# A change to a kernel

A Trainium2 kernel in raw Bass. Each change is traced through the code before it is run; then its result is given, and at the end why.

## The inputs

From the reference program:

~~~python
kernel_name = 'mk_gnn_ffn_d1_gnn_r8_20da40'
~~~

The reference program's inputs, by name, type and shape:

~~~text
x: float32 [1250, 512]
src: int32 [20000]
dst: int32 [20000]
edge_weight1: float32 [20000, 1]
L0_gnn_eps: float32 [4]
L0_gnn_We: float32 [4, 1, 512]
L0_gnn_be: float32 [4, 512]
L0_gnn_W1: float32 [4, 512, 512]
L0_gnn_b1: float32 [4, 512]
L0_gnn_gamma: float32 [4, 512]
L0_gnn_beta: float32 [4, 512]
L0_gnn_W2: float32 [4, 512, 512]
L0_gnn_b2: float32 [4, 512]
L0_ffn_gate_w: float32 [64, 512]
L0_ffn_w1: float32 [64, 512, 256]
L0_ffn_w3: float32 [64, 512, 256]
L0_ffn_w2: float32 [64, 256, 512]
L0_ffn_sw1: float32 [512, 512]
L0_ffn_sw3: float32 [512, 512]
L0_ffn_sw2: float32 [512, 512]
~~~

## The kernel

This version passes the check below. Parts that the changes do not touch are left out, as marked.

~~~python
import concourse.bass as bass
from concourse import mybir
from contextlib import ExitStack
F32, BF16 = mybir.dt.float32, mybir.dt.bfloat16
I32, U32 = mybir.dt.int32, mybir.dt.uint32
ALU = mybir.AluOpType
ACT = mybir.ActivationFunctionType
AX = mybir.AxisListType
P = 128
N, D, E, L = 1250, 512, 20000, 4
NT = -(-N // P)
NP = NT * P
LAST = N - (NT - 1) * P
KC = D // P
EP = 125
EC = E // EP
BN_EPS = LN_EPS = 1e-5
HB = NT // 2
HALF_MAX = (E - 1) // P + 1 + HB - 1
MAIN = [-(-E * HB * P // N // P) + HB // 2 + 1 + 3, -(-E * (N - HB * P) // N // P) + HB // 2 + 3]
MT = sum(MAIN)
RING = 8
assert MT % RING == 0
PARTS = [0, P, 3 * P, 6 * P, NP]
PRE = 2 * RING
BODY = 2 * KC * RING
assert PRE + BODY <= MAIN[1]
OVER = [HALF_MAX - m for m in MAIN]
OV0 = [MT + RING, MT + RING + OVER[0]]
COLS = MT + RING + sum(OVER)
B_AT = 1024
FULL = -(-E // P)
RROWS = FULL + 1
PADP = 32
PADS = RROWS * P - E
assert PADS % PADP == 0
NX, KX, HX = 64, 2, 256
CAP = 1024
SCALE = 2.5
XOVER = (N * KX - 1) // P
XT = NX + XOVER
XC = HX // P
WR = 4
EARLY = 4
REC = 4
class Chain:
    def __init__(self, engine, sem):
        self.engine, self.sem, self.base, self.n = engine, sem, 0, 0
    def __call__(self, instruction):
        self.mark(instruction)
        self.wait()
    def mark(self, instruction):
        instruction.then_inc(self.sem, 1)
        self.n += 1
    def count(self):
        return self.base + self.n
    def wait(self):
        self.engine.wait_ge(self.sem, self.count())
    def enter(self, i, per):
        self.before, self.per = self.base + self.n, per
        self.base, self.n = self.before + i * per, 0
    def leave(self, rounds):
        assert self.n == self.per, (self.n, self.per)
        self.base, self.n = self.before + rounds * self.per, 0
def at_least(engine, sem, value):
    if not isinstance(value, int) or value > 0:
        engine.wait_ge(sem, value)
def build(nc, x, src, dst, ew, eps, We, be, W1, b1, gamma, beta, W2, b2,
          gate_w, xw1, xw3, xw2, sw1, sw3, sw2, out, scratch):
    xb_dram, rec_dram, xn_dram, tok_dram, y_dram = scratch
    with ExitStack() as ctx:
        def sb(name, shape, dt=F32):
            return ctx.enter_context(nc.sbuf_tensor(name, shape, dt))
        def sem(name):
            return ctx.enter_context(nc.semaphore(name))
# ... lines 76 to 103 left out
        srcE, ewE, slotF, slotT, slotI, recE, memb, cumu = inside(
            turned, [(EP, (EC,), t) for t in (I32, F32, F32, F32, U32)]
            + [(EP, (EC, REC), F32), (EP, (NT + 1, EC), F32), (EP, (NT, EC), F32)])
        vrow, brow, tmpc, padrec = inside(
            hidden_, [(P, (COLS,), F32)] * 3 + [(PADP, (PADS // PADP, REC), F32)])
        dstE, buckI, buckE = inside(rows, [(EP, (EC + 1,), t) for t in (I32, I32, F32)])
        lg, both, run, pos, slotm, oh0 = inside(
# ... lines 111 to 131 left out
        TS = sb("TS", [P, NT])
        Dd = sb("Dd", [P, NT + 1])
        DD = sb("DD", [P, NT])
        bankI = sb("bankI", [P, COLS], I32)
        NCH = -(-COLS // P)
        rowsel = sb("rowsel", [P, NCH], U32)
# ... lines 138 to 140 left out
        ccol = sb("ccol", [P, NCH, NT])
        idxT = sb("idxT", [P, COLS], U32)
        wT = sb("wT", [P, COLS])
        dloc = sb("dloc", [P, COLS])
        rec4 = sb("rec4", [EP, 4, REC])
        idx4 = sb("idx4", [EP, 4], U32)
# ... lines 147 to 189 left out
        tokT = sb("tokT", [P, XT], I32)
        ztab = sb("ztab", [P, XT], I32)
        sgm = sb("sgm", [P, NT, KX])
        gden = sb("gden", [P, NT])
        gate = sb("gate", [P, KX, NT])
        eovF = sb("eovF", [P, XOVER])
        eovI = sb("eovI", [P, XOVER], I32)
        nov = sb("nov", [P, 1], I32)
        shsig = sb("shsig", [P, 2, 320])
        w13 = sb("w13", [P, WR, KC, 2, HX])
        w2e = sb("w2e", [P, WR, XC, D])
        icur = sb("icur", [P, WR], I32)
        xe = ring[:, 0:WR, :]
        ps = ctx.enter_context(nc.psum_tensor("ps", [P, 8, D], F32))
        s_idle = sem("idle")
        s_const = sem("constants")
        s_colid = sem("column_numbers")
        s_zro = sem("zero_bf16")
        s_ldx = sem("x_loaded")
        s_ldd = sem("destinations_loaded")
        s_lde = sem("edges_loaded")
        s_padm = sem("pad_records_made")
        s_rec = sem("records_made")
        s_recw = sem("records_stored")
        s_slot = sem("slots_known")
        s_rot = sem("row_totals_known")
        s_cntp = sem("counts_summed")
        s_uns = sem("order_known")
        s_rsel = sem("row_numbers_ready")
        s_pc = sem("pool_constants")
        s_c4 = sem("pool_copies")
        s_gen = sem("dve_slots_chain")
        s_scat = sem("records_scattered")
        s_rowg = sem("record_rows_gathered")
        s_plane = sem("record_planes_turned")
        s_idx = sem("sources_ready")
        s_tab = sem("tile_tables_ready")
        s_dve = sem("dve_chain")
        s_act = sem("act_chain")
        s_res = sem("residual_added")
        s_ln = sem("layernorm_sums")
        s_lnq = sem("layernorm_roots")
        s_lwe = sem("We_loaded")
        s_lw1 = sem("W1_loaded")
        s_lw2 = sem("W2_b2_loaded")
        s_lbe = sem("be_loaded")
        s_ldv = sem("vectors_loaded")
        s_vt = sem("vectors_turned")
        s_vec = sem("layer_vectors_ready")
        s_sg = sem("staged")
        s_st = sem("x_be_stored")
        s_first = sem("first_indices")
        s_g = [sem(f"gathered{k}") for k in range(RING)]
        s_y = sem("messages_summed")
        s_m = sem("messages_ready")
        s_free = sem("ring_slots_free")
        s_zero = sem("acc_zeroed")
        s_hin = sem("aggregate_read")
        s_tr = sem("bank_filled")
        s_ra = sem("bank_read_by_act")
        s_rd = sem("bank_read_by_dve")
        s_var = sem("bn_variance")
        s_root = sem("bn_root")
        s_bn = sem("bn_ready")
        s_gt = sem("hidden_ready")
        s_xs = sem("x_relu")
        s_og = [sem(f"over_gathered{h}") for h in range(2)]
        s_oi = [sem(f"over_index{h}") for h in range(2)]
        s_oy = [sem(f"over_summed{h}") for h in range(2)]
        s_om = [sem(f"over_message{h}") for h in range(2)]
        s_ou = [sem(f"over_used{h}") for h in range(2)]
        s_gw = sem("gate_loaded")
        s_gt4 = sem("gate_turned")
# ... lines 263 to 312 left out
        def hold(engine, s, value):
            engine.wait_ge(s, value)
            engine.sem_inc(s_idle, 1)
        def halves(l):
            return [(h, sum(MAIN[:h]), MAIN[h] // RING, MAIN[h] % RING) for h in range(2)]
        block = ctx.enter_context(nc.Block())
        @block.sync
        def _(sp):
            xr = x[0:(NT - 1) * P, :].rearrange("(t p) d -> p t d", p=P)
            sp.dma_start(dstE[:, 0:EC], dst.rearrange("(p c) -> p c", p=EP)).then_inc(s_ldd, 16)
            sp.wait_ge(s_const, 1)
            sp.dma_start(dstE[0:EP - 1, EC:EC + 1], dst.rearrange("(p c) -> p c", p=EP)[1:EP, 0:1],
                         allow_slow_non_contiguous=True).then_inc(s_ldd, 16)
            sp.dma_start(srcE[:, :], src.rearrange("(p c) -> p c", p=EP)).then_inc(s_lde, 16)
            sp.dma_start(ewE[:, :], ew.rearrange("(p c) o -> p (c o)", p=EP)).then_inc(s_lde, 16)
            sp.wait_ge(s_const, 2)
            sp.dma_start(hin[:, 0:NT - 1, :], xr).then_inc(s_ldx, 16)
            sp.dma_start(hin[0:LAST, NT - 1, :], x[(NT - 1) * P:N, :]).then_inc(s_ldx, 16)
# ... lines 331 to 344 left out
            def load_expert(e, k, done):
                sp.dma_start(w13[:, k, :, 0, :], xw1[bass.ds(e, 1), :, :].rearrange("o (p k) n -> (o p) k n", k=KC)).then_inc(done, 16)
                sp.dma_start(w13[:, k, :, 1, :], xw3[bass.ds(e, 1), :, :].rearrange("o (p k) n -> (o p) k n", k=KC)).then_inc(done, 16)
                sp.dma_start(w2e[:, k, :, :], xw2[bass.ds(e, 1), :, :].rearrange("o (p k) n -> (o p) k n", k=XC)).then_inc(done, 16)
            sp.wait_ge(s_rot, 1)
            with sp.Fori(0, L) as l:
# ... lines 351 to 354 left out
                for t in range(NT):
                    hold(sp, s_sg, l * NT + t + 1)
                    sp.dma_start(xb_dram[t * P:(t + 1) * P, :], hin[:, t, :]).then_inc(s_st, 16)
                hold(sp, s_rd, 10 + l * NT)
                sp.dma_start(w2s[:, :, :], W2[bass.ds(l, 1), :, :].rearrange("o (k p) n -> p (o k) n", p=P)).then_inc(s_lw2, 16)
                sp.dma_start(b2b[:, :], b2[bass.ds(l, 1), :].rearrange("o d -> (o d)").partition_broadcast(P)).then_inc(s_lw2, 16)
# ... lines 361 to 365 left out
            sp.dma_start(xres[0:LAST, NT - 1, :], x[(NT - 1) * P:N, :]).then_inc(s_ldx, 16)
            sp.wait_ge(s_rd, 10 + L * NT)
            sp.dma_start(w1s[:, :, :], sw1.rearrange("(p k) n -> p k n", k=KC)).then_inc(s_swl, 16)
            sp.dma_start(w3s[:, :, :], sw3.rearrange("(p k) n -> p k n", k=KC)).then_inc(s_swl, 16)
# ... lines 370 to 380 left out
            def store_y(j, k):
                at_least(sp, s_yc, j + 1)
                sp.dma_start(y_dram[bass.ds(j * P, P), :], ysb[:, k, :]).then_inc(s_ys[k], 16)
            def expert_traffic(j, k):
                sp.wait_ge(s_g2, j - WR + 1)
                load_expert(j, k, s_w[k])
                if not isinstance(j, int) or j > WR:
                    store_y(j - WR - 1, (k - 1) % WR)
# ... lines 389 to 399 left out
                def traffic(o):
                    at_least(sp, s_va, o * 3)
                    e = sp.value_load(eovI[0:1, bass.ds(o, 1)], min_val=0, max_val=NX - 1)
                    load_expert(e, 0, s_vw)
                    sp.wait_ge(s_va, o * 3 + 3)
                    sp.dma_start(y_dram[bass.ds((o + NX) * P, P), :], ysb[:, 0, :]).then_inc(s_vs, 16)
# ... lines 406 to 412 left out
            sp.wait_ge(s_out, 16 * NT)
        @block.gpsimd
        def _(pool):
            nc.gpsimd.memset(dstE[:, EC:EC + 1], 1 << 20).then_inc(s_const, 1)
            nc.gpsimd.memset(hin[:, NT - 1, :], 0.0).then_inc(s_const, 1)
            nc.gpsimd.memset(padrec[:, :, :], 0.0).then_inc(s_pc, 1)
            nc.gpsimd.memset(recE[:, :, 3], 0.0).then_inc(s_rec, 1)
            nc.gpsimd.memset(ones[:, :], 1.0).then_inc(s_pc, 1)
            nc.gpsimd.memset(ident[:, :], 0.0).then_inc(s_pc, 1)
            pool.wait_ge(s_pc, 3)
            nc.gpsimd.memset(padrec[:, :, 1], 65536.0).then_inc(s_padm, 1)
            nc.gpsimd.iota(colid[:, :], [[P, NCH]], base=0, channel_multiplier=1,
                           allow_small_or_imprecise_dtypes=True).then_inc(s_colid, 1)
            nc.gpsimd.affine_select(out=below[:, :], in_=ones[:, :], compare_op=ALU.is_gt, fill=0.0, base=0,
                                    pattern=[[1, P]], channel_multiplier=-1).then_inc(s_const, 1)
            nc.gpsimd.affine_select(out=ident[:, :], in_=ident[:, :], compare_op=ALU.not_equal, fill=1.0, base=0,
                                    pattern=[[-1, P]], channel_multiplier=1).then_inc(s_const, 1)
            nc.gpsimd.iota(lane[:, :], [[1, P]], base=0, channel_multiplier=0,
                           allow_small_or_imprecise_dtypes=True).then_inc(s_const, 1)
            for a, n, v in ((0, MAIN[0], 0), (MAIN[0], MAIN[1], B_AT), (MT, RING, 0),
                            (OV0[0], OVER[0], MAIN[0]), (OV0[1], OVER[1], B_AT + MAIN[1])):
                nc.gpsimd.iota(vrow[:, a:a + n], [[1, n]], base=v, channel_multiplier=0,
                               allow_small_or_imprecise_dtypes=True).then_inc(s_const, 1)
            nc.gpsimd.affine_select(out=valid[:, :], in_=ones[:, 0:1], compare_op=ALU.is_gt, fill=0.0, base=LAST,
                                    pattern=[[0, 1]], channel_multiplier=-1).then_inc(s_const, 1)
            nc.gpsimd.iota(tokid[:, :], [[P, NT]], base=0, channel_multiplier=1).then_inc(s_const, 1)
            pool.wait_ge(s_uns, 1)
            pool.wait_ge(s_recw, 32)
            recs = rec_dram.rearrange("r (e c) -> (r e) c", c=REC)
            unsorted = pool.value_load(unsI[0:1, 0:1], min_val=0, max_val=E)
            def scatter(i):
                nc.gpsimd.tensor_copy(rec4[:, :, :], recE[:, bass.ds(i * 4, 4), :]).then_inc(s_c4, 1)
                nc.gpsimd.tensor_copy(idx4[:, :], slotI[:, bass.ds(i * 4, 4)]).then_inc(s_c4, 1)
                hold(pool, s_c4, i * 2 + 2)
                for k in range(4):
                    pool.indirect_dma_start(recs, bass.IndirectOffsetOnAxis(ap=idx4[:, k:k + 1], axis=0),
                                            rec4[:, k, :], None).then_inc(s_scat, 16)
            with pool.If(unsorted > 0):
                pool.wait_ge(s_slot, 1)
                scatter(0)
                with pool.Fori(1, EC // 4) as i:
                    hold(pool, s_scat, 64 * i)
                    scatter(i)
                pool.wait_ge(s_scat, 64 * (EC // 4))
            pool.wait_ge(s_rsel, 1)
            for c in range(NCH):
                n = min(P, COLS - c * P)
                pool.indirect_dma_start(ring[0:n, c, :], None, rec_dram,
                                        bass.IndirectOffsetOnAxis(ap=rowsel[0:n, c:c + 1], axis=0)).then_inc(s_rowg, 16)
            needed = [pool.value_load(flagI[0:1, h:h + 1], min_val=0, max_val=HALF_MAX) for h in range(2)]
            with pool.Fori(0, L) as l:
                hold(pool, s_st, (l + 1) * NT * 16)
                def gather(t, k):
                    hold(pool, s_free, l * MT + t + 1)
                    pool.indirect_dma_start(ring[:, k, :], None, xb_dram,
                                            bass.IndirectOffsetOnAxis(ap=cur[:, k:k + 1], axis=0)).then_inc(s_g[k], 16)
                for h, first, groups, rest in halves(l):
                    with pool.Fori(0, groups) as g:
                        for k in range(RING):
                            gather(first + g * RING + k, (first + k) % RING)
                    for k in range(rest):
                        gather(first + groups * RING + k, (first + k) % RING)
                    with pool.If(needed[h] > MAIN[h]):
                        with pool.Fori(0, OVER[h]) as o:
                            hold(pool, s_ou[h], l * OVER[h] + o + 1)
                            nc.gpsimd.tensor_copy(ovi[:, :], idxT[:, bass.ds(o + OV0[h], 1)]).then_inc(s_oi[h], 1)
                            hold(pool, s_oi[h], l * OVER[h] + o + 1)
                            pool.indirect_dma_start(ovx[:, :], None, xb_dram,
                                                    bass.IndirectOffsetOnAxis(ap=ovi[:, :], axis=0)).then_inc(s_og[h], 16)
            pool.wait_ge(s_const, 12)
            pool.wait_ge(s_ztw, 16)
            pool.wait_ge(s_tabx, 1)
            for k in range(KX):
                for t in range(NT):
                    n = min(P, N - t * P)
                    pool.indirect_dma_start(tok_dram, bass.IndirectOffsetOnAxis(ap=tabx[0:n, k, t:t + 1], axis=0),
                                            tokid[0:n, t:t + 1], None).then_inc(s_scx, 16)
            pool.wait_ge(s_tok, 16)
            pool.wait_ge(s_xnw, 16 * NT)
            def tokens(g, k):
                if not isinstance(g, int):
                    hold(pool, s_tx, (g - 1) * WR + k + 1)
                nc.gpsimd.tensor_copy(icur[:, k:k + 1], tokT[:, bass.ds(g * WR + k, 1)]).then_inc(s_ic, 1)
                hold(pool, s_ic, g * WR + k + 1)
                pool.indirect_dma_start(xe[:, k, :], None, xn_dram,
                                        bass.IndirectOffsetOnAxis(ap=icur[:, k:k + 1], axis=0)).then_inc(s_xg[k], 16)
            for k in range(WR):
# ... lines 500 to 505 left out
            with pool.If(over > 0):
                pool.wait_ge(s_tx, NX)
                def over_tokens(o):
                    if not isinstance(o, int):
                        hold(pool, s_vp, o * 4)
                    nc.gpsimd.tensor_copy(icur[:, 0:1], tokT[:, bass.ds(o + NX, 1)]).then_inc(s_vi, 1)
                    hold(pool, s_vi, o + 1)
                    pool.indirect_dma_start(xe[:, 0, :], None, xn_dram,
                                            bass.IndirectOffsetOnAxis(ap=icur[:, 0:1], axis=0)).then_inc(s_vg, 16)
                over_tokens(0)
# ... lines 516 to 521 left out
            for u in range(KX * NT):
                at_least(pool, s_fa2, u - RING + 1)
                n = min(P, N - u // KX * P)
                pool.indirect_dma_start(ring[0:n, u % RING, :], None, y_dram,
                                        bass.IndirectOffsetOnAxis(ap=slotx[0:n, u % KX, u // KX:u // KX + 1], axis=0)
                                        ).then_inc(s_yg[u % RING], 16)
        @block.scalar
        def _(act):
# ... lines 530 to 545 left out
            act.wait_ge(s_first, 1)
            act.sem_inc(s_free, RING)
            act.sem_inc(s_xs, NT)
            with act.Fori(0, L) as l:
                def message(t, k):
                    act.wait_ge(s_y, (l * MT + t + 1) * 2)
                    nc.scalar.activation(ring[:, k, :], ring[:, k, :], ACT.Relu).then_inc(s_m, 1)
                    nc.scalar.copy(cur[:, k:k + 1], idxT[:, bass.ds(t + RING, 1)]).then_inc(s_m, 1)
                def turned_in(t, bank):
                    act.wait_ge(s_tr, l * 36 + (t if t < HB else t - HB + 13) + 1)
                    nc.scalar.copy(hinT[:, :, t * P:(t + 1) * P],
                                   ps[:, bank, :].rearrange("p (k n) -> p k n", k=KC)).then_inc(s_ra, 1)
                def product(h, q, c, bank):
                    act.wait_ge(s_tr, l * 36 + h * 13 + HB + q * KC + c + 1)
                    nc.scalar.activation(h1T[:, c, bass.ds(q * 320 + h * HB * P, 320)], ps[:, bank, 0:320], ACT.Identity,
                                         bias=vec[:, 0, c:c + 1]).then_inc(s_ra, 1)
                with act.Fori(0, MAIN[0] // RING) as g:
# ... lines 563 to 566 left out
                def overflow(h):
                    with act.If(needed[h] > MAIN[h]):
                        with act.Fori(0, OVER[h]) as o:
                            act.wait_ge(s_oy[h], (l * OVER[h] + o + 1) * 2)
                            nc.scalar.activation(ovx[:, :], ovx[:, :], ACT.Relu).then_inc(s_om[h], 1)
                overflow(0)
                hold(act, s_vec, l + 1)
                for t in range(PRE):
                    message(MAIN[0] + t, (MAIN[0] + t) % RING)
                    if t % RING == RING - 1:
                        for b in range(3) if t < RING else range(3, HB):
                            turned_in(b, 5 + b % 3)
                with act.Fori(0, 2) as q:
# ... lines 580 to 585 left out
                overflow(1)
                for b in range(HB):
                    turned_in(HB + b, 5 + (13 + b) % 3)
                for q in range(2):
                    for c in range(KC):
                        product(1, q, c, 5 + (13 + HB + q * KC + c) % 3)
                act.wait_ge(s_var, 1 + l + 1)
                nc.scalar.activation(bsq[:, :], bve[:, :], ACT.Sqrt).then_inc(s_root, 1)
# ... lines 594 to 615 left out
            def turned(j, k):
                act.wait_ge(s_tx, j + 1)
                at_least(act, s_g1, j - 1)
                nc.scalar.copy(xeT[:, k % 2, :, :].rearrange("p k n -> p (k n)"), ps[:, k % 2, :]).then_inc(s_xt, 1)
            def sigmoid(j, k):
                act.wait_ge(s_g1, j + 1)
                at_least(act, s_hh, j - 1)
                nc.scalar.activation(sg[:, k % 2, :], ps[:, 2 + k % 2, 0:HX], ACT.Sigmoid).then_inc(s_sig, 1)
            def result(j, k, turn):
                act.wait_ge(s_g2, j + 1)
                at_least(act, s_ys[k], turn * 16)
                nc.scalar.copy(ysb[:, k, :], ps[:, 6 + k % 2, :]).then_inc(s_yc, 1)
            def step(g, k):
                j = g * WR + k
                static = isinstance(j, int)
                if not static or j < NX:
                    sigmoid(j, k)
                if not static or j + 1 < NX:
                    turned(j + 1, (k + 1) % WR)
                if not static or j >= 1:
                    result(j - 1, (k - 1) % WR, g + (k - 1) // WR)
            turned(0, 0)
            for k in range(WR):
                step(0, k)
            with act.Fori(1, NX // WR - 1) as g:
                for k in range(WR):
                    step(g, k)
            for k in range(WR + 1):
                step(NX // WR - 1 + k // WR, k % WR)
            act.wait_ge(s_xrt, 1)
            over = act.value_load(nov[0:1, 0:1], min_val=0, max_val=XOVER)
            with act.If(over > 0):
                act.wait_ge(s_ys[0], 16 * (NX // WR))
                def over_act(o):
                    act.wait_ge(s_vp, o * 4 + 1)
                    nc.scalar.copy(xeT[:, 0, :, :].rearrange("p k n -> p (k n)"), ps[:, 0, :]).then_inc(s_va, 1)
                    act.wait_ge(s_vp, o * 4 + 2)
                    nc.scalar.activation(sg[:, 0, :], ps[:, 2, 0:HX], ACT.Sigmoid).then_inc(s_va, 1)
                    act.wait_ge(s_vp, o * 4 + 4)
                    at_least(act, s_vs, o * 16)
                    nc.scalar.copy(ysb[:, 0, :], ps[:, 6, :]).then_inc(s_va, 1)
                over_act(0)
                with act.Fori(1, XOVER) as o:
                    over_act(o)
        @block.vector
        def _(dve):
            chain = Chain(dve, s_dve)
            V = nc.vector
            def rsqrt_step():
                chain(V.reciprocal(t1[:, :], t1[:, :]))
                chain(V.tensor_tensor(t2[:, :], t1[:, :], t1[:, :], ALU.mult))
                chain(V.tensor_tensor(t2[:, :], t2[:, :], t0[:, :], ALU.mult))
                chain(V.tensor_scalar(t2[:, :], t2[:, :], -0.5, 1.5, ALU.mult, ALU.add))
                chain(V.tensor_tensor(t1[:, :], t1[:, :], t2[:, :], ALU.mult))
            dve.sem_inc(s_hin, 1)
            dve.sem_inc(s_var, 1)
            V.memset(zeros_h[:, :], 0.0).then_inc(s_zro, 1)
            V.memset(ztab[:, :], 0).then_inc(s_ztab, 1)
            chain(V.memset(zrow[:, :], 0.0))
            dve.wait_ge(s_colid, 1)
            chain(V.tensor_copy(vcol[:, :], colid[:, :]))
            shift = 0
            for a, v in ((MAIN[0], B_AT), (MT, 0), (OV0[0], MAIN[0]), (OV0[1], B_AT + MAIN[1])):
                chain(V.tensor_scalar(tcol[:, :], colid[:, :], float(a), float(v - a - shift), ALU.is_ge, ALU.mult))
                chain(V.tensor_tensor(vcol[:, :], vcol[:, :], tcol[:, :], ALU.add))
                shift = v - a
            dve.wait_ge(s_ldd, 32)
            chain(V.tensor_scalar(buckI[:, :], dstE[:, :], 7, None, ALU.arith_shift_right))
            chain(V.tensor_copy(buckE[:, :], buckI[:, :]))
            for b in range(NT):
                chain.mark(V.tensor_scalar(memb[:, b, :], buckE[:, 0:EC], float(b), None, ALU.is_equal))
            chain(V.tensor_tensor(memb[:, NT, :], buckE[:, 0:EC], buckE[:, 1:EC + 1], ALU.is_gt))
            V.tensor_reduce(rowtot[:, :], memb[:, :, :], AX.X, ALU.add).then_inc(s_rot, 1)
            dve.wait_ge(s_cntp, 2)
            chain(V.tensor_copy(cnt[:, :], ps[:, 1, 0:NT + 1]))
            V.tensor_copy(unsI[:, :], cnt[0:1, NT:NT + 1]).then_inc(s_uns, 1)
            chain(V.tensor_tensor_scan(upto[:, :], cnt[:, 0:NT], zrow[:, 0:NT], 0.0, ALU.add, ALU.add))
            chain(V.tensor_tensor(start[:, :], upto[:, :], cnt[:, 0:NT], ALU.subtract))
            chain.mark(V.tensor_copy(rowI[:, 0, :], start[:, :]))
            chain(V.tensor_scalar(rowI[:, 1, :], upto[:, :], -1.0, None, ALU.add))
            chain(V.tensor_scalar(rowI[:, :, :], rowI[:, :, :], 7, None, ALU.arith_shift_right))
            chain(V.tensor_copy(row01[:, :, :], rowI[:, :, :]))
            chain(V.scalar_tensor_tensor(tiles[:, :], row01[:, 1, :], 1.0, row01[:, 0, :], ALU.add, ALU.subtract))
            for h in range(2):
                s = slice(h * HB, (h + 1) * HB)
                chain(V.tensor_tensor_scan(TS[:, s], tiles[:, s], zrow[:, 0:HB], float(h * B_AT), ALU.add, ALU.add))
            chain.mark(V.tensor_scalar(flagI[0:1, 0:1], TS[0:1, HB - 1:HB], 0.0, None, ALU.add))
            chain(V.tensor_scalar(flagI[0:1, 1:2], TS[0:1, NT - 1:NT], float(-B_AT), None, ALU.add))
            chain.mark(V.memset(Dd[:, 0:1], 0.0))
            chain(V.tensor_tensor(TS[:, :], TS[:, :], tiles[:, :], ALU.subtract))
            chain(V.tensor_tensor(Dd[:, 1:NT + 1], row01[:, 0, :], TS[:, :], ALU.subtract))
            chain(V.tensor_tensor(DD[:, :], Dd[:, 1:NT + 1], Dd[:, 0:NT], ALU.subtract))
            cols = [P, NCH, NT]
            chain(V.tensor_tensor(ccol[:, :, :], vcol[:, :].unsqueeze(2).broadcast_to(cols),
                                  TS[:, :].unsqueeze(1).broadcast_to(cols), ALU.is_ge))
            chain(V.tensor_tensor(ccol[:, :, :], ccol[:, :, :], DD[:, :].unsqueeze(1).broadcast_to(cols), ALU.mult))
            chain(V.tensor_reduce(tcol[:, :], ccol[:, :, :], AX.X, ALU.add))
            chain(V.tensor_tensor(tcol[:, :], tcol[:, :], vcol[:, :], ALU.add))
            V.tensor_scalar(rowsel[:, :], tcol[:, :], float(FULL), None, ALU.min).then_inc(s_rsel, 1)
            needed = [dve.value_load(flagI[0:1, h:h + 1], min_val=0, max_val=HALF_MAX) for h in range(2)]
            unsorted = dve.value_load(unsI[0:1, 0:1], min_val=0, max_val=E)
            with dve.If(unsorted > 0):
                slots = Chain(dve, s_gen)
                slots(V.tensor_tensor(prior[:, :], ps[0:EP, 0, 0:NT], start[0:EP, :], ALU.add))
                for b in range(NT):
                    slots(V.tensor_tensor_scan(cumu[:, b, :], memb[:, b, :], zrow[0:EP, :], 0.0, ALU.add, ALU.add))
                    slots(V.tensor_scalar(slotT[:, :], cumu[:, b, :], prior[:, b:b + 1], -1.0, ALU.add, ALU.add))
                    slots(V.tensor_tensor(slotT[:, :], slotT[:, :], memb[:, b, :], ALU.mult))
                    if b == 0:
                        slots(V.tensor_copy(slotF[:, :], slotT[:, :]))
                    else:
                        slots(V.tensor_tensor(slotF[:, :], slotF[:, :], slotT[:, :], ALU.add))
                V.tensor_copy(slotI[:, :], slotF[:, :]).then_inc(s_slot, 1)
            dve.wait_ge(s_ldx, 48)
            for t in range(NT):
                chain.mark(V.bn_stats(st[:, t, :], hin[:, t, :]))
            chain.wait()
            for t in range(NT):
                chain.mark(V.bn_aggr(mv[:, t, :], st[:, t, :]))
            chain.wait()
            V.tensor_scalar(t0[:, :], mv[:, :, 1], LN_EPS, None, ALU.add).then_inc(s_ln, 1)
            dve.wait_ge(s_lnq, 1)
            rsqrt_step()
            V.scalar_tensor_tensor(t2[:, :], mv[:, :, 0], -1.0, t1[:, :], ALU.mult, ALU.mult).then_inc(s_ln, 1)
            dve.wait_ge(s_lbe, 16)
            for t in range(NT):
                dve.wait_ge(s_xn0, t + 1)
                V.tensor_tensor(hin[:, t, :], xs[:, t, :], beb[:, :], ALU.add).then_inc(s_sg, 1)
            dve.wait_ge(s_plane, 1)
            V.tensor_copy(idxT[:, :], ps[:, 0, 0:COLS]).then_inc(s_idx, 1)
            chain(V.tensor_copy(wT[:, :], ps[:, 2, 0:COLS]))
            chain(V.tensor_scalar(epsb[:, :], epsb[:, :], 1.0, None, ALU.add))
            dve.wait_ge(s_const, 11)
            chain(V.tensor_scalar(brow[:, :], vrow[:, :], 0.0, -1.0, ALU.mult, ALU.add))
            for b in range(NT):
                chain(V.scalar_tensor_tensor(brow[:, :], vrow[:, :], TS[:, b:b + 1], brow[:, :], ALU.is_ge, ALU.add))
            V.scalar_tensor_tensor(dloc[:, :], brow[:, :], float(-P), ps[:, 1, 0:COLS], ALU.mult, ALU.add).then_inc(s_tab, 1)
            chain(V.tensor_scalar(tmpc[:, :], vrow[:, :], float(B_AT), float(-HB), ALU.is_ge, ALU.mult))
            V.tensor_tensor(bankI[:, :], tmpc[:, :], brow[:, :], ALU.add).then_inc(s_tab, 1)
            dve.wait_ge(s_tab, 2)
            dve.wait_ge(s_vt, 1)
            chain(V.tensor_copy(vecs[:, :, :, :].rearrange("p v l c -> p (v l c)"), ps[:, 7, 0:3 * L * KC]))
            dve.wait_ge(s_gt4, 1)
            chain(V.tensor_copy(gT[:, :, :].rearrange("p k e -> p (k e)"), ps[:, 6, 0:KC * NX]))
            dve.sem_inc(s_rd, 10)
            with dve.Fori(0, L) as l:
                chain.enter(l, CH_LAYER)
                V.tensor_copy(vec[:, :, :], vecs[:, :, bass.ds(l, 1), :].rearrange("p v o c -> p v (o c)")).then_inc(s_vec, 1)
                hold(dve, s_lwe, (l + 1) * 16)
                def edges(t, k, turn):
                    dve.wait_ge(s_g[k], (l * (MT // RING) + turn + 1) * 16)
                    V.tensor_scalar(oneh[:, k, :], lane[:, :], dloc[:, bass.ds(t, 1)], None, ALU.is_equal).then_inc(s_y, 1)
                    V.scalar_tensor_tensor(ring[:, k, :], web[:, :], wT[:, bass.ds(t, 1)], ring[:, k, :],
                                           ALU.mult, ALU.add).then_inc(s_y, 1)
                for h, first, groups, rest in halves(l):
                    with dve.Fori(0, groups) as g:
                        for k in range(RING):
                            edges(first + g * RING + k, (first + k) % RING, g + (first + k) // RING)
                    for k in range(rest):
                        edges(first + groups * RING + k, (first + k) % RING, groups + (first + k) // RING)
                    with dve.If(needed[h] > MAIN[h]):
                        with dve.Fori(0, OVER[h]) as o:
                            dve.wait_ge(s_og[h], (l * OVER[h] + o + 1) * 16)
                            V.tensor_scalar(ovh[:, :], lane[:, :], dloc[:, bass.ds(o + OV0[h], 1)], None,
                                            ALU.is_equal).then_inc(s_oy[h], 1)
                            V.scalar_tensor_tensor(ovx[:, :], web[:, :], wT[:, bass.ds(o + OV0[h], 1)], ovx[:, :],
                                                   ALU.mult, ALU.add).then_inc(s_oy[h], 1)
                        hold(dve, s_ou[h], (l + 1) * OVER[h] + 1)
                    dve.wait_ge(s_free, RING + l * MT + first + MAIN[h])
                    for b in range(HB):
                        t = h * HB + b
                        if h == 0:
                            dve.wait_ge(s_xs, l * NT + NT)
                        V.scalar_tensor_tensor(hin[:, t, :], xs[:, t, :], epsb[:, bass.ds(l, 1)], ps[:, b, :],
                                               ALU.mult, ALU.add).then_inc(s_hin, 1)
                for h in range(2):
                    for q in range(2):
                        for c in range(KC):
                            a = h * HB * P + q * 320
                            n = min(320, N - a)
                            dve.wait_ge(s_ra, l * 26 + h * 13 + HB + q * KC + c + 1)
                            chain.mark(V.bn_stats(bst[:, c, h * 2 + q, :], h1T[:, c, a:a + n]))
                hold(dve, s_dve, chain.count())
                for c in range(KC):
                    chain.mark(V.bn_aggr(bmv[:, c, :], bst[:, c, :, :].rearrange("p a b -> p (a b)")))
                chain.wait()
                V.tensor_scalar(bve[:, :], bmv[:, :, 1], BN_EPS, None, ALU.add).then_inc(s_var, 1)
                dve.wait_ge(s_root, l + 1)
                chain(V.reciprocal(brs[:, :], bsq[:, :]))
# ... lines 805 to 812 left out
                def second(t):
                    dve.wait_ge(s_tr, l * 36 + 26 + t + 1)
                    return V.tensor_tensor(xs[:, t, :], ps[:, 5 + (26 + t) % 3, :], b2b[:, :], ALU.add).then_inc(s_rd, 1)
                with dve.If(l < L - 1):
                    hold(dve, s_lbe, (l + 2) * 16)
                    for t in range(NT):
                        second(t)
                        dve.wait_ge(s_rd, 10 + l * NT + t + 1)
                        V.scalar_tensor_tensor(hin[:, t, :], xs[:, t, :], 0.0, beb[:, :], ALU.max, ALU.add).then_inc(s_sg, 1)
                with dve.If(l > L - 2):
                    dve.wait_ge(s_ldx, 80)
                    for t in range(NT):
                        second(t)
                        dve.wait_ge(s_rd, 10 + (L - 1) * NT + t + 1)
                        V.scalar_tensor_tensor(xs[:, t, :], xs[:, t, :], 0.0, xres[:, t, :], ALU.max, ALU.add).then_inc(s_res, 1)
                        dve.wait_ge(s_res, t * 2 + 1)
# ... lines 829 to 833 left out
            chain.wait()
            V.tensor_scalar(t0[:, :], mv[:, :, 1], LN_EPS, None, ALU.add).then_inc(s_ln, 1)
            dve.wait_ge(s_lnq, 2)
            rsqrt_step()
# ... lines 838 to 844 left out
            chain.wait()
            dve.sem_inc(s_gat, 1)
            for t in range(NT):
                chain.mark(V.max_index(i8[:, t, :], m8[:, t, :], lg[:, t, :]))
# ... lines 849 to 851 left out
            for k in range(KX):
                chain(V.tensor_tensor(oh[k][:, :, :], lane[:, 0:NX].unsqueeze(1).broadcast_to(every),
                                      i8f[:, :, k:k + 1].broadcast_to(every), ALU.is_equal))
                chain(V.tensor_scalar(oh[k][:, NT - 1, :], oh[k][:, NT - 1, :], valid[:, :], None, ALU.mult))
            chain(V.tensor_tensor(both[:, :, :], oh[0][:, :, :], oh[1][:, :, :], ALU.add))
            chain(V.memset(run[:, 0, :], 0.0))
            for t in range(NT):
                chain(V.tensor_tensor(run[:, t + 1, :], run[:, t, :], both[:, t, :], ALU.add))
            V.tensor_scalar(b128[:, :], lane[:, 0:NX], float(P), None, ALU.mult).then_inc(s_run, 1)
            def shared(u):
                q, c = divmod(u, KC)
                v = h1T[:, c, q * 320:(q + 1) * 320]
                dve.wait_ge(s_ssg, u + 1)
                chain(V.tensor_tensor(v, shsig[:, u % 2, :], ps[:, 4 + u % 2 * 2, 0:320], ALU.mult))
                V.tensor_tensor(v, v, ps[:, 5 + u % 2 * 2, 0:320], ALU.mult).then_inc(s_shh, 1)
# ... lines 867 to 872 left out
            chain(V.tensor_copy(cntx[:, :], ps[:, 3, 256:256 + NX]))
            chain(V.tensor_scalar(ovn[:, :], cntx[:, :], float(P - 1), None, ALU.add))
            chain(V.tensor_copy(ovnI[:, :], ovn[:, :]))
            chain(V.tensor_scalar(ovnI[:, :], ovnI[:, :], 7, None, ALU.arith_shift_right))
            chain(V.tensor_copy(ovn[:, :], ovnI[:, :]))
            chain(V.tensor_scalar(ovn[:, :], ovn[:, :], -1.0, 0.0, ALU.add, ALU.max))
            chain(V.tensor_tensor_scan(ovs[:, :], ovn[:, :], zrow[:, 0:NX], 0.0, ALU.add, ALU.add))
            chain(V.tensor_copy(nov[:, :], ovs[:, NX - 1:NX]))
            chain(V.tensor_tensor(bdif[:, :], ovs[:, :], ovn[:, :], ALU.subtract))
            chain(V.tensor_scalar(bdif[:, :], bdif[:, :], float(NX - 1), float(P), ALU.add, ALU.mult))
            chain(V.tensor_tensor(bdif[:, :], bdif[:, :], b128[:, :], ALU.subtract))
            shared(2)
            chain(V.tensor_scalar(slotm[:, :, :], pos[:, :, :], float(P), None, ALU.is_ge))
            chain(V.tensor_tensor(slotm[:, :, :], slotm[:, :, :], bdif[:, :].unsqueeze(1).broadcast_to(every), ALU.mult))
            chain(V.tensor_tensor(slotm[:, :, :], slotm[:, :, :], b128[:, :].unsqueeze(1).broadcast_to(every), ALU.add))
# ... lines 888 to 895 left out
            chain(V.tensor_copy(selI[:, :, :], sel[:, :, :]))
            chain(V.tensor_scalar(hiI[:, :, :], selI[:, :, :], 7, None, ALU.arith_shift_right))
            chain(V.tensor_scalar(selI[:, :, :], selI[:, :, :], P - 1, None, ALU.bitwise_and))
            V.scalar_tensor_tensor(tabx[:, :, :], selI[:, :, :], float(XT), hiI[:, :, :], ALU.mult, ALU.add).then_inc(s_tabx, 1)
            dve.wait_ge(s_sgm, 1)
            chain(V.tensor_tensor(gden[:, :], sgm[:, :, 0], sgm[:, :, 1], ALU.add))
            chain(V.tensor_scalar(gden[:, :], gden[:, :], 1e-20, None, ALU.add))
            chain(V.reciprocal(gden[:, :], gden[:, :]))
            chain(V.tensor_scalar(selp[:, :, :], selp[:, :, :], float(CAP), SCALE, ALU.is_lt, ALU.mult))
            for k in range(KX):
                chain(V.tensor_tensor(gate[:, k, :], sgm[:, :, k], gden[:, :], ALU.mult))
# ... lines 907 to 909 left out
            chain(V.tensor_tensor(cmpx[:, :, :], lane[:, 0:XOVER].unsqueeze(2).broadcast_to(ovall),
                                  ovs[:, :].unsqueeze(1).broadcast_to(ovall), ALU.is_ge))
            chain(V.tensor_reduce(eovF[:, :], cmpx[:, :, :], AX.X, ALU.add))
            chain(V.tensor_scalar(eovF[:, :], eovF[:, :], float(NX - 1), None, ALU.min))
            V.tensor_copy(eovI[:, :], eovF[:, :]).then_inc(s_xrt, 1)
            for u in range(4 + KX, 16):
                shared(u)
            def shared_sum(t):
                dve.wait_ge(s_so, t + 1)
                V.tensor_tensor(xs[:, t, :], xs[:, t, :], ps[:, t % 2, :], ALU.add).then_inc(s_sod, 1)
            for t in range(EARLY):
                shared_sum(t)
            def hidden(j, k):
                dve.wait_ge(s_sig, j + 1)
                at_least(dve, s_th, j - 1)
                V.tensor_tensor(hh[:, k % 2, :], sg[:, k % 2, :], ps[:, 2 + k % 2, 0:HX], ALU.mult).then_inc(s_hm, 1)
                dve.wait_ge(s_hm, j + 1)
                V.tensor_tensor(hh[:, k % 2, :], hh[:, k % 2, :], ps[:, 2 + k % 2, HX:2 * HX], ALU.mult).then_inc(s_hh, 1)
            def hidden_turned(j, k):
                dve.wait_ge(s_th, j + 1)
                at_least(dve, s_g2, j - 1)
                hold(dve, s_th, j + 1)
                V.tensor_copy(hT[:, k % 2, :, :].rearrange("p k n -> p (k n)"), ps[:, 4 + k % 2, 0:XC * P]).then_inc(s_ht, 1)
            def step(g, k):
                j = g * WR + k
                static = isinstance(j, int)
                if not static or j < NX:
                    hidden(j, k)
                    hidden_turned(j, k)
# ... lines 939 to 952 left out
            for u in range(KX * NT):
# ... lines 954 to 965 left out
                if k:
                    dve.wait_ge(s_fa2, u + 1)
                    dve.sem_inc(s_fa, 1)
        @block.tensor
        def _(pe):
            T = nc.tensor
            pe.wait_ge(s_rot, 1)
            pe.wait_ge(s_const, 5)
            T.matmul(ps[0:EP, 0, 0:NT], below[0:EP, 0:EP], rowtot[:, 0:NT], start=True, stop=True).then_inc(s_cntp, 1)
            T.matmul(ps[:, 1, 0:NT + 1], ones[0:EP, :], rowtot[:, :], start=True, stop=True).then_inc(s_cntp, 1)
# ... lines 976 to 978 left out
            for f in range(3):
                for c in range(NCH):
                    n = min(P, COLS - c * P)
                    last = T.transpose(ps[:, f, c * P:c * P + n], ring[0:n, c, :].rearrange("p (e f) -> p f e", f=REC)[:, f, :],
                                       ident[0:n, 0:n])
# ... lines 984 to 989 left out
            last.then_inc(s_gt4, 1)
            pe.wait_ge(s_tab, 2)
            pe.wait_ge(s_zro, 1)
            pe.sem_inc(s_ou[0], 1)
            pe.sem_inc(s_ou[1], 1)
            with pe.Fori(0, L) as l:
                def clear(h):
                    for b in range(HB):
                        if h == 1:
                            pe.wait_ge(s_hin, 1 + l * NT + b + 1)
                        T.matmul(ps[:, b, :], zeros_h[:, 0:P], zeros_h[:, :], start=True, stop=False, skip_group_check=True)
                def add(t, k):
                    bank = pe.value_load(bankI[0:1, bass.ds(t, 1)], min_val=0, max_val=HB - 1)
                    pe.wait_ge(s_m, (l * MT + t + 1) * 2)
                    T.matmul(ps[:, bass.ds(bank, 1), :], oneh[:, k, :], ring[:, k, :], start=False, stop=False,
                             skip_group_check=True).then_inc(s_free, 1)
                def freed(u):
                    if u < 3:
                        pe.wait_ge(s_rd, 10 + (l * NT) + (u - 3 + 1 + 0) + 0)
                    elif u - 3 < 26:
                        pe.wait_ge(s_ra, l * 26 + u - 3 + 1)
                    else:
                        pe.wait_ge(s_rd, 10 + l * NT + u - 3 - 26 + 1)
                def overflow(h):
                    with pe.If(needed[h] > MAIN[h]):
                        with pe.Fori(0, OVER[h]) as o:
                            bank = pe.value_load(bankI[0:1, bass.ds(o + OV0[h], 1)], min_val=0, max_val=HB - 1)
                            pe.wait_ge(s_om[h], l * OVER[h] + o + 1)
                            T.matmul(ps[:, bass.ds(bank, 1), :], ovh[:, :], ovx[:, :], start=False, stop=False,
                                     skip_group_check=True).then_inc(s_ou[h], 1)
                def turn_in(t, use):
                    pe.wait_ge(s_hin, 1 + l * NT + t + 1)
                    freed(use)
                    for k in range(KC):
                        last = T.transpose(ps[:, 5 + use % 3, k * P:(k + 1) * P],
                                           hin[:, t, :].rearrange("p (d k) -> p k d", k=KC)[:, k, :], ident[:, :])
                    last.then_inc(s_tr, 1)
                def product(h, q, c, bank):
                    for k in range(KC):
                        last = T.matmul(ps[:, bank, 0:320], w1s[:, k, c * P:(c + 1) * P],
                                        hinT[:, k, bass.ds(q * 320 + h * HB * P, 320)], start=k == 0, stop=k == KC - 1)
                    last.then_inc(s_tr, 1)
                clear(0)
# ... lines 1033 to 1039 left out
                for t in range(PRE):
# ... lines 1041 to 1044 left out
                    if t == RING // 2 + RING - 1:
                        for b in range(3, HB):
                            turn_in(b, b)
                hold(pe, s_lw1, (l + 1) * 16)
                with pe.Fori(0, 2) as q:
                    for c in range(KC):
                        for k in range(RING):
                            add(MAIN[0] + PRE + (q * KC + c) * RING + k, (MAIN[0] + k) % RING)
                            if k == RING // 2 - 1:
                                pe.wait_ge(s_ra, l * 26 + q * KC + c + HB + (0 if c < 1 else -1))
                                product(0, q, c, 6 + c % 2)
                for t in range(MAIN[0] + PRE + BODY, MT):
# ... lines 1057 to 1059 left out
                for b in range(HB):
                    turn_in(HB + b, 13 + b)
                pe.wait_ge(s_ra, l * 26 + 13 + HB)
                for q in range(2):
                    for c in range(KC):
# ... lines 1065 to 1092 left out
            def shared_up(u):
                q, c = divmod(u, KC)
                at_least(pe, s_shh, u - 1)
                for v, w in ((4, w1s), (5, w3s)):
                    for k in range(KC):
                        last = T.matmul(ps[:, v + u % 2 * 2, 0:320], w[:, k, c * P:(c + 1) * P], hinT[:, k, q * 320:(q + 1) * 320],
                                        start=k == 0, stop=k == KC - 1)
                last.then_inc(s_sp, 1)
# ... lines 1101 to 1110 left out
            def shared_down(t):
                pe.wait_ge(s_shh, KC * (((t + 1) * P - 1) // 320 + 1))
                at_least(pe, s_sod, t - 1)
                for k in range(KC):
                    last = T.matmul(ps[:, t % 2, :], h1T[:, k, t * P:(t + 1) * P], w2s[:, k, :], start=k == 0, stop=k == KC - 1)
                last.then_inc(s_so, 1)
# ... lines 1117 to 1119 left out
            def turn_x(k):
                for c in range(KC):
                    last = T.transpose(ps[:, k % 2, c * P:(c + 1) * P],
                                       xe[:, k, :].rearrange("p (d k) -> p k d", k=KC)[:, c, :], ident[:, :])
                return last
            def up(k):
                for c in range(KC):
                    last = T.matmul(ps[:, 2 + k % 2, :], xeT[:, k % 2, c, :], w13[:, k, c, :, :].rearrange("p a n -> p (a n)"),
                                    start=c == 0, stop=c == KC - 1)
                return last
            def turn_h(k):
                for c in range(XC):
                    last = T.transpose(ps[:, 4 + k % 2, c * P:(c + 1) * P],
                                       hh[:, k % 2, :].rearrange("p (d k) -> p k d", k=XC)[:, c, :], ident[:, :])
                return last
            def down(k):
                for c in range(XC):
                    last = T.matmul(ps[:, 6 + k % 2, :], hT[:, k % 2, c, :], w2e[:, k, c, :], start=c == 0, stop=c == XC - 1)
                return last
            def turned(j, k, turn):
                pe.wait_ge(s_xg[k], (turn + 1) * 16)
                at_least(pe, s_xt, j - 1)
                turn_x(k).then_inc(s_tx, 1)
# ... lines 1143 to 1186 left out
CH_LAYER = 16 + 4 + 6
_INS = ["x", "src", "dst", "edge_weight1", "L0_gnn_eps", "L0_gnn_We", "L0_gnn_be", "L0_gnn_W1", "L0_gnn_b1",
        "L0_gnn_gamma", "L0_gnn_beta", "L0_gnn_W2", "L0_gnn_b2", "L0_ffn_gate_w", "L0_ffn_w1", "L0_ffn_w3",
        "L0_ffn_w2", "L0_ffn_sw1", "L0_ffn_sw3", "L0_ffn_sw2"]
def kernel(**inputs):
# ... lines 1192 to 1196 left out
    for name in _INS:
        a = np.ascontiguousarray(inputs[name])
        arrays[f"in_{name}"] = a
        args.append(nc.dram_tensor(f"in_{name}", a.shape, mybir.dt.from_np(a.dtype), kind="ExternalInput").ap())
    out = nc.dram_tensor("out", (N, D), F32, kind="ExternalOutput").ap()
    scratch = [nc.dram_tensor("x_rows", (NP, D), F32).ap(), nc.dram_tensor("records", (RROWS, P * REC), F32).ap(),
               nc.dram_tensor("token_rows", (NP, D), F32).ap(), nc.dram_tensor("token_table", (P * XT, 1), I32).ap(),
               nc.dram_tensor("expert_rows", (XT * P, D), F32).ap()]
# ... lines 1205 to 1207 left out
~~~

## The check

Each version is built for the chip and then run in the instruction-level simulator with its race detector on. The run must end, and the outputs must be finite and agree with the reference within bounds. A version can fail by a data race, a semaphore race, a deadlock, NaN or inf, wrong values, a read of memory that it has not written, or a refusal by the build. The simulator fills memory that was never written with NaN and refuses most reads of bytes that still belong to an earlier tile. The race detector takes semaphore waits and drains, with what follows from them, as order. Queue order serves between TensorE's matmuls and transposes, except in the row-tile case below; on another engine it does not order a compute instruction's write after an earlier compute instruction's read, whatever the distance. It also counts as data races, when nothing orders them, two engines on one PSUM bank and 32-partition quadrant, reads included; two matmuls from different row tiles of one tiling mode into one bank and quadrant; and two Pool instructions in which different Q7 cores both read or both write the same 16 partitions, the cores being counted from each operand's start partition. A wait on an engine's compute instruction covers its earlier compute instructions. Most reads of SBUF or PSUM bytes last written under another tensor's name are refused, padding included.

## Change 1, to the kernel above

~~~diff
--- before.py
+++ after.py
@@ -223,6 +223,7 @@
         s_rowg = sem("record_rows_gathered")
         s_plane = sem("record_planes_turned")
         s_idx = sem("sources_ready")
+        s_brow = sem("overflow_buckets")
         s_tab = sem("tile_tables_ready")
         s_dve = sem("dve_chain")
         s_act = sem("act_chain")
@@ -459,6 +460,17 @@
                 n = min(P, COLS - c * P)
                 pool.indirect_dma_start(ring[0:n, c, :], None, rec_dram,
                                         bass.IndirectOffsetOnAxis(ap=rowsel[0:n, c:c + 1], axis=0)).then_inc(s_rowg, 16)
+            v, w, x1 = vrow[:, OV0[0]:COLS], brow[:, OV0[0]:COLS], tmpc[:, OV0[0]:COLS]
+            nc.gpsimd.tensor_scalar(w, v, 0.0, -1.0, ALU.mult, ALU.add).then_inc(s_brow, 1)
+            for b in range(NT):
+                pool.wait_ge(s_brow, b * 2 + 1)
+                nc.gpsimd.tensor_scalar(x1, v, TS[:, b:b + 1], None, ALU.is_ge).then_inc(s_brow, 1)
+                pool.wait_ge(s_brow, b * 2 + 2)
+                nc.gpsimd.tensor_tensor(w, w, x1, ALU.add).then_inc(s_brow, 1)
+            pool.wait_ge(s_brow, NT * 2 + 1)
+            nc.gpsimd.tensor_scalar(x1, v, float(B_AT), float(-HB), ALU.is_ge, ALU.mult).then_inc(s_brow, 1)
+            pool.wait_ge(s_brow, NT * 2 + 2)
+            nc.gpsimd.tensor_tensor(bankI[:, OV0[0]:COLS], x1, w, ALU.add).then_inc(s_brow, 1)
             needed = [pool.value_load(flagI[0:1, h:h + 1], min_val=0, max_val=HALF_MAX) for h in range(2)]
             with pool.Fori(0, L) as l:
                 hold(pool, s_st, (l + 1) * NT * 16)
@@ -667,6 +679,7 @@
                 chain(V.tensor_tensor(t2[:, :], t2[:, :], t0[:, :], ALU.mult))
                 chain(V.tensor_scalar(t2[:, :], t2[:, :], -0.5, 1.5, ALU.mult, ALU.add))
                 chain(V.tensor_tensor(t1[:, :], t1[:, :], t2[:, :], ALU.mult))
+            dve.sem_inc(s_rd, 10)
             dve.sem_inc(s_hin, 1)
             dve.sem_inc(s_var, 1)
             V.memset(zeros_h[:, :], 0.0).then_inc(s_zro, 1)
@@ -746,18 +759,19 @@
             chain(V.tensor_copy(wT[:, :], ps[:, 2, 0:COLS]))
             chain(V.tensor_scalar(epsb[:, :], epsb[:, :], 1.0, None, ALU.add))
             dve.wait_ge(s_const, 11)
-            chain(V.tensor_scalar(brow[:, :], vrow[:, :], 0.0, -1.0, ALU.mult, ALU.add))
+            a = OV0[0]
+            chain(V.tensor_scalar(brow[:, 0:a], vrow[:, 0:a], 0.0, -1.0, ALU.mult, ALU.add))
             for b in range(NT):
-                chain(V.scalar_tensor_tensor(brow[:, :], vrow[:, :], TS[:, b:b + 1], brow[:, :], ALU.is_ge, ALU.add))
+                chain(V.scalar_tensor_tensor(brow[:, 0:a], vrow[:, 0:a], TS[:, b:b + 1], brow[:, 0:a], ALU.is_ge, ALU.add))
+            dve.wait_ge(s_brow, NT * 2 + 3)
             V.scalar_tensor_tensor(dloc[:, :], brow[:, :], float(-P), ps[:, 1, 0:COLS], ALU.mult, ALU.add).then_inc(s_tab, 1)
-            chain(V.tensor_scalar(tmpc[:, :], vrow[:, :], float(B_AT), float(-HB), ALU.is_ge, ALU.mult))
-            V.tensor_tensor(bankI[:, :], tmpc[:, :], brow[:, :], ALU.add).then_inc(s_tab, 1)
+            chain(V.tensor_scalar(tmpc[:, 0:a], vrow[:, 0:a], float(B_AT), float(-HB), ALU.is_ge, ALU.mult))
+            V.tensor_tensor(bankI[:, 0:a], tmpc[:, 0:a], brow[:, 0:a], ALU.add).then_inc(s_tab, 1)
             dve.wait_ge(s_tab, 2)
             dve.wait_ge(s_vt, 1)
             chain(V.tensor_copy(vecs[:, :, :, :].rearrange("p v l c -> p (v l c)"), ps[:, 7, 0:3 * L * KC]))
             dve.wait_ge(s_gt4, 1)
             chain(V.tensor_copy(gT[:, :, :].rearrange("p k e -> p (k e)"), ps[:, 6, 0:KC * NX]))
-            dve.sem_inc(s_rd, 10)
             with dve.Fori(0, L) as l:
                 chain.enter(l, CH_LAYER)
                 V.tensor_copy(vec[:, :, :], vecs[:, :, bass.ds(l, 1), :].rearrange("p v o c -> p v (o c)")).then_inc(s_vec, 1)
~~~

### Trace

1. The hunks, in order.
 - A new semaphore `s_brow`.
 - Pool, after the row gathers: 24 − 1 = 23 new instructions on `vrow`, `brow`, `tmpc`, `TS` and `bankI`, columns `OV0[0]:COLS`.
 - DVE: `dve.sem_inc(s_rd, 10)` moves to the head of the stream.
 - DVE: its `brow`, `tmpc` and `bankI` work narrows to `0:a`, a = `OV0[0]`. It waits `s_brow >= NT * 2 + 3` before `dloc`.
 - The old `s_rd` increment before the layer loop goes.

2. Count of `s_brow`. N = 1250 gives NT = 10. The first Pool instruction makes 1. For b = 0 the wait is 1, then values 2 and 3; b = 4 waits 9 and 10, ending at 11; b = 9 waits 19 and 20, ending at 21. The tail waits 21, makes 22, waits 22, makes 23. DVE waits for 23. One engine increments, and each wait is for everything issued so far, so no other increment can meet it.

3. Do the in-place updates hold? `x1` is written at b, then added into `w` after a wait. The next write of `x1` waits for that add, which covers the earlier read. The last `tmpc` write waits for 21. Closed by `pool.wait_ge(s_brow, b * 2 + 1)` and its pair.

4. Are values and columns the same? `MT + RING` is the start of overflow, and the two overflow iotas cover `OV0[0]` to `COLS`. The old step was (v >= TS[b]) + brow; the new one writes the comparison and adds it. These are small integers, exact in fp32. `bankI` = (v >= 1024)·(−5) + bucket, as before. DVE writes `0:a` of `brow` and `bankI`, so the union is whole.

5. Are the operands legal on Pool? All are SBUF, starting at partition 0, over 128 partitions. `TS[:, b:b + 1]` is a per-partition scalar. No PSUM operand is given to Pool; the `ps[:, 1, ...]` read stays on DVE. Each core works on its own 16 partitions, so core sharing does not arise.

6. Is `TS` final when Pool reads it? Its last write is the chained subtract of `tiles`, ahead of the `s_rsel` increment. Pool has `pool.wait_ge(s_rsel, 1)` before the gathers. That closes it.

7. Who writes `vrow[:, OV0[0]:COLS]`, and what orders that before the new first read? The writers are Pool iotas. `s_const` counts: dstE 1, hin 2, below 3, ident 4, lane 5, five `vrow` iotas 6 to 10, valid 11, tokid 12. The overflow parts are increments 9 and 10. The reader is `nc.gpsimd.tensor_scalar(w, v, 0.0, -1.0, ...)`, with no `s_const` wait in front.

8. Does some other wait cover those iotas? `pool.wait_ge(s_pc, 3)` comes before them. `s_uns` comes from DVE after `s_cntp` 2; PE waited only `s_const` 5, which reaches `lane`. `s_rsel` adds DVE work, and DVE's `dve.wait_ge(s_const, 11)` is far below it. `s_recw` follows record stores, whose SP lines are left out; the printed Pool contributions to them (`s_rec`, `s_padm`) precede the `vrow` iotas. The gathers' `s_rowg` is not waited on by Pool. So neither direct nor inherited order appears on the unconditional path.

9. There is one conditional cover. In `pool.If(unsorted > 0)`, `scatter(0)` issues two copies and holds on `s_c4 >= 2`. A wait on those later Pool instructions covers the iotas. With destinations in bucket order, `unsorted` is 0 and the branch is skipped. The input generator is not printed. The record store in original order followed by an optional scatter is shaped for destinations that already arrive ordered, which makes the skipped branch plausible.

10. Does Pool queue order suffice? The Trainium skill's GPSIMD engine reference says completion does not hold back the next Pool instruction, with each core going on at its own pace. The check takes semaphore waits and drains as order on this engine. The surrounding code agrees: it waits `s_pc` 3 before rewriting `padrec` and `ident`, and `s_const` 12 before using `tokid`. With `unsorted` 0 the first new read of `vrow` is therefore a read after an unordered write.

11. Next, the moved `s_rd` increment. PE's `freed(0..2)` at l = 0 waits for 8, 9, 10, now met at once. Could `turn_in` overwrite bank 6 or 7 before DVE copies `gT` or `vecs`? `turn_in(0, 0)` first waits `s_hin >= 2`; the initial 1 is from `sem_inc`, and the second comes from the layer's residual instruction, after both chained copies. Bank safety closes there.

12. What else did the late increment hold back? `hold(sp, s_rd, 10 + l * NT)` precedes the `w2s` and `b2b` loads. At l = 0 they now need only `s_sg` 10 on SP, which DVE reaches before `s_plane`, `s_vt` and `s_gt4`. Formerly those DMAs followed the PE transposes of vectors and gate. Is staging for these rows placed in `w2s` or `b2b`? The allocations and SP loads are left out, so no printed line closes this or proves it. Any overlap would be an unordered DMA write against a PE read.

13. Is `bankI` safe for PE? PE's overflow `value_load` follows `pe.wait_ge(s_tab, 2)`. The second `s_tab` increment is behind DVE's wait on `s_brow` 23, which includes Pool's last write. Later reuse of `hidden_` by the layer is behind the same wait through `s_vec`.

14. Is there a cycle? Pool's new block needs only `s_rsel` and itself. DVE's `s_plane` needs the gathers, issued before the block. Both advance.

15. Weighing. Counts, values and the handoff to DVE and PE are sound. The open place is the first Pool read of `vrow`, ordered only if the scatter branch runs. The early `w2s`/`b2b` load is a second exposure of the same class. The forecast is a data race, on Pool's `vrow` overflow columns first; a pass would need unsorted destinations and no staging under `w2s` or `b2b`.

Verdict before the run: it fails with a data race (chance of passing: 30 in 100).

### Result

The version was refused by the build.

~~~text
AssertionError: tensor_tensor on nc.gpsimd: an integer add needs in0, in1 and out of one dtype, got dt.float32, dt.float32 and dt.int32 (neuron-cc: NCC_EBIR028 "Integer TensorTensor operation add requires matching dtypes for all operands"); convert first, or use nc.vector.tensor_tensor
  line 1219, in kernel: build(nc, *args, out, scratch)
  line 415, in build: @block.gpsimd
  line 473, in _: nc.gpsimd.tensor_tensor(bankI[:, OV0[0]:COLS], x1, w, ALU.add).then_inc(s_brow, 1)
~~~

## Trying a fix

The message refuses the last new Pool instruction, line 473: `nc.gpsimd.tensor_tensor(bankI[:, OV0[0]:COLS], x1, w, ALU.add)`. `x1` and `w` are views of `tmpc` and `brow`, both F32, while `bankI` is I32, so in0 and in1 are float32 and out is int32. The change set this off by moving that add to Pool. The loop's `tensor_tensor(w, w, x1, ALU.add)` is all F32. The repair tried here adds in F32 and converts apart. `x1` is free for the sum, whereas `w` must keep the buckets for `dloc`. The copy raises the final `s_brow` from 23 to 24, so DVE must wait for 24. Separately, steps 7 to 10 show `vrow` read without order when the scatter is skipped; `s_const` 12 supplies it.

~~~diff
--- before.py
+++ after.py
@@ -461,4 +461,5 @@
                 pool.indirect_dma_start(ring[0:n, c, :], None, rec_dram,
                                         bass.IndirectOffsetOnAxis(ap=rowsel[0:n, c:c + 1], axis=0)).then_inc(s_rowg, 16)
+            pool.wait_ge(s_const, 12)
             v, w, x1 = vrow[:, OV0[0]:COLS], brow[:, OV0[0]:COLS], tmpc[:, OV0[0]:COLS]
             nc.gpsimd.tensor_scalar(w, v, 0.0, -1.0, ALU.mult, ALU.add).then_inc(s_brow, 1)
@@ -471,5 +472,7 @@
             nc.gpsimd.tensor_scalar(x1, v, float(B_AT), float(-HB), ALU.is_ge, ALU.mult).then_inc(s_brow, 1)
             pool.wait_ge(s_brow, NT * 2 + 2)
-            nc.gpsimd.tensor_tensor(bankI[:, OV0[0]:COLS], x1, w, ALU.add).then_inc(s_brow, 1)
+            nc.gpsimd.tensor_tensor(x1, x1, w, ALU.add).then_inc(s_brow, 1)
+            pool.wait_ge(s_brow, NT * 2 + 3)
+            nc.gpsimd.tensor_copy(bankI[:, OV0[0]:COLS], x1).then_inc(s_brow, 1)
             needed = [pool.value_load(flagI[0:1, h:h + 1], min_val=0, max_val=HALF_MAX) for h in range(2)]
             with pool.Fori(0, L) as l:
@@ -764,5 +767,5 @@
             for b in range(NT):
                 chain(V.scalar_tensor_tensor(brow[:, 0:a], vrow[:, 0:a], TS[:, b:b + 1], brow[:, 0:a], ALU.is_ge, ALU.add))
-            dve.wait_ge(s_brow, NT * 2 + 3)
+            dve.wait_ge(s_brow, NT * 2 + 4)
             V.scalar_tensor_tensor(dloc[:, :], brow[:, :], float(-P), ps[:, 1, 0:COLS], ALU.mult, ALU.add).then_inc(s_tab, 1)
             chain(V.tensor_scalar(tmpc[:, 0:a], vrow[:, 0:a], float(B_AT), float(-HB), ALU.is_ge, ALU.mult))
~~~

The add now has one dtype, and a waited copy turns exact small integers into `bankI`. The count ends at 24, which DVE awaits before `s_tab`. All 12 increments of `s_const` are issued before the new wait, so it cannot block and it orders the `vrow` iotas. The remaining risk is the early `s_rd` increment: step 12's `w2s` and `b2b` loads may meet staging in left-out lines. That keeps the expectation only moderately favourable. Chance of passing: 62 in 100.

The patched version passed the check.

The run confirms that the float32 add and the waited `nc.gpsimd.tensor_copy` are accepted and that the final count of 24 holds; it was not run on a chip. The patch cures the refusal for the check and keeps all the moved work on Pool, at the price of one more instruction and two more waits there. `pool.wait_ge(s_const, 12)` was not tested alone, so the `vrow` race it closes is not proven; a count of 10 would already cover the overflow iotas. Steps 7 to 10 do not fully show that race either: the SP lines that store the records are left out, and whether the scatter is skipped depends on inputs that are not printed.

## Why change 1 failed

The rule comes from the message: on `nc.gpsimd` an integer `tensor_tensor` add needs one dtype for both inputs and the output. It is raised while `build` emits the Pool block, so no wait or value was tested in that version. Before the change the same add stood on the Vector engine, as `V.tensor_tensor(bankI[:, :], tmpc[:, :], brow[:, :], ALU.add)`, and the engine was what protected it: the message itself offers that form.

On a chip. The build refuses this version, so no program exists and nothing reaches a chip.

The trace in hindsight. Step 5 went wrong. It asked "Are the operands legal on Pool?" and settled it by memory space, start partition and partition count: "All are SBUF, starting at partition 0". It never compared dtypes. The Trainium skill's GPSIMD engine reference describes Pool's exact integer add for inputs and output of one 32-bit integer dtype; that marks the mixed add as the one to question.

Step 4 passes over the float-to-int32 output of the moved add.

Step 15 builds on step 5: its forecast of a data race was wrong, and so were its terms for a pass, since the build refuses this version whatever the order of the destinations.

Steps 7 to 10 name a second, likely fault, the unordered first read of `vrow`. The patched version has a wait that closes it; no run reached that read without the wait. Step 12's doubt about the early `w2s` and `b2b` loads named no proven overlap, and the moved `s_rd` increment stands unchanged in the patched version, which passed.

To carry over. When an elementwise add is moved from the Vector engine to Pool, set the declared dtypes of both inputs and the output side by side, because on `nc.gpsimd` an integer `tensor_tensor` add is refused unless both inputs and the output have one dtype; here the inputs were float32 and the output int32.
